# A change to a kernel

A Trainium2 kernel in raw Bass. Each change is traced through the code before it is run; then its result is given, and at the end why.

## The inputs

From the reference program:

~~~python
kernel_name = 'mk_macaron_d1_jaxref_r4_59a0f5'
~~~

The reference program's inputs, by name, type and shape:

~~~text
L0_attn_x: float32 [8, 1024, 256]
L0_attn_W: float32 [256, 256]
L0_attn_k_norm_w: float32 [16]
L0_attn_o_norm_w: float32 [256]
L0_attn_o_norm_b: float32 [256]
L0_attn_eta_raw: float32 [16]
L0_attn_lam_logit: float32 [16]
L0_ffn_wf: float32 [256, 256]
L0_ffn_uf: float32 [256, 256]
L0_ffn_bf: float32 [256]
L0_ffn_wi: float32 [256, 256]
L0_ffn_ui: float32 [256, 256]
L0_ffn_bi: float32 [256]
L0_ffn_wc: float32 [256, 256]
L0_ffn_uc: float32 [256, 256]
L0_ffn_bc: float32 [256]
L0_ffn_wo: float32 [256, 256]
L0_ffn_uo: float32 [256, 256]
L0_ffn_bo: float32 [256]
L0_ffn_in_c: float32 [256]
~~~

## The kernel

This version passes the check below. Parts that the changes do not touch are left out, as marked.

~~~python
from contextlib import ExitStack
import concourse.bass as bass
from concourse import mybir
F32 = mybir.dt.float32
I32 = mybir.dt.int32
ALU = mybir.AluOpType
ACT = mybir.ActivationFunctionType
AX = mybir.AxisListType
P = 128
B, L, D, H = 8, 1024, 256, 16
HD = D // H
KT = D // P
NB = L // P
C = 8
SUB = C // 2
CH = P // C
VH = HD // 2
LN_EPS = 1e-5
RMS_EPS = 1.1920928955078125e-07
MAGIC = float(0x5F3759DF)
EF_W = P * 2 * HD
KG_W = P * HD
ROW = EF_W + KG_W + P
WF, WI, WC, WO, WS, UF, UI, UC, UO = range(9)
class Link:
    def __init__(self, eng, sem, base):
        self.eng, self.sem, self.at = eng, sem, base
    def __call__(self, ins):
        ins.then_inc(self.sem, 1)
        self.at = self.at + 1
        return self.at
    def wait(self):
        self.eng.wait_ge(self.sem, self.at)
    def wait_pos(self):
        wait_pos(self.eng, self.sem, self.at)
RSQRT_OPS = 11
LN_OPS = RSQRT_OPS + 1
def rsqrt(eng, link, y, x, a, src, eps, scale, ops):
    for k in ops:
        if k == 0:
# ... lines 41 to 52 left out
class LayerNorm:
    def __init__(self, stats, unread, name, sem):
# ... lines 55 to 58 left out
        self.found, self.applied = sem(f"{name}_found"), sem(f"{name}_applied")
    def sums(self, act, n, src, tiles):
        def mean(b):
            act.activation(self.unread[:, b % 2, :], src[:, b, :], ACT.Copy, scale=-1.0 / D,
                           accum_out=self.neg_mean[:, b:b + 1]).then_inc(self.summed, 1)
        def distance(b):
            act.wait_ge(self.summed, 8 * n + b + 1)
            wait_pos(act, self.spread, 8 * n + b - 1)
            act.activation(self.unread[:, 2 + b % 2, :], src[:, b, :], ACT.Square, bias=self.neg_mean[:, b:b + 1],
                           accum_out=self.total[:, b:b + 1]).then_inc(self.spread, 1)
        if tiles[0] == 0:
            wait_pos(act, self.found, LN_OPS * n)
        wait_pos(act, self.summed, 8 * n + tiles[0])
        for b in tiles:
            mean(b)
            if b > tiles[0]:
                distance(b - 1)
        distance(tiles[-1])
    def coefficients(self, dve, n, ops=range(LN_OPS)):
        link = Link(dve, self.found, n * LN_OPS + ops[0])
        if ops[0] == 0:
            dve.wait_ge(self.spread, 8 * (n + 1))
            wait_pos(dve, self.applied, 8 * n)
        link.wait_pos()
        rsqrt(dve, link, self.rs, self.x, self.a, self.total, LN_EPS, 1.0 / D, [k for k in ops if k < RSQRT_OPS])
        if ops[-1] == RSQRT_OPS:
            link.wait()
            link(dve.tensor_tensor(self.nm, self.neg_mean, self.rs, ALU.mult))
    def coefficients_bn(self, dve, n, src, stats):
# ... lines 88 to 98 left out
        link(dve.scalar_tensor_tensor(out=self.nm, in0=stats[:, :, 6], scalar=-1.0, in1=self.rs,
                                      op0=ALU.mult, op1=ALU.mult))
    def apply(self, act, n, dst, src, tiles):
        act.wait_ge(self.found, (n + 1) * LN_OPS)
        for b in tiles:
            act.activation(dst[:, b, :], src[:, b, :], ACT.Identity, bias=self.nm[:, b:b + 1],
                           scale=self.rs[:, b:b + 1]).then_inc(self.applied, 1)
class Block:
# ... lines 107 to 109 left out
        self.real = not self.fixed or 0 <= self.n < NB
        self.landed = 16 * (u + 1) if self.fixed else 16 * u + 16
    def ahead(self, d):
        q = (self.p + d) % 2
        return Block(self.u + (self.p + d - q) // 2, q)
    @property
    def reuses(self):
        return not self.fixed or self.n >= 2
def wait_pos(eng, sem, value):
    if not isinstance(value, int) or value > 0:
        eng.wait_ge(sem, value)
def build(nc, x, weights, cols, rows, lanes, out):
    ctx = ExitStack()
    with ctx:
        def sb(name, shape):
            return ctx.enter_context(nc.sbuf_tensor(name, shape, F32))[:]
        def sem(name):
            return ctx.enter_context(nc.semaphore(name))
        x1_d = nc.dram_tensor("x1_scratch", (NB, P, B, D), F32).ap()
        efk_d = nc.dram_tensor("efk_scratch", (NB, P, ROW), F32).ap()
# ... lines 130 to 144 left out
        def rows_of(k):
            return io[:, k * B * D:(k + 1) * B * D].rearrange("p (b d) -> p b d", b=B)
        xn, xt = rows_of(0), [rows_of(3), rows_of(4)]
# ... lines 148 to 161 left out
        sums = prod_v[:, 0:CH * 2 * HD].rearrange("p (n w) -> p n w", w=2 * HD)
        def part(n, w=B * D):
            return area[:, n * B * D:n * B * D + w]
# ... lines 165 to 168 left out
        def alpha_of(buf):
            return buf[:, EF_W + KG_W:ROW]
        def diagonal(v, m):
            return v[:, :, m * C:m * C + (C - m - 1) * (C + 1) + 1:C + 1]
        ps = [ctx.enter_context(nc.psum_tensor(f"ps{k}", [P, 512], F32))[:] for k in range(8)]
# ... lines 174 to 177 left out
        GATES = [(w, u, j * D + m * P, m) for w, u, j in ((WF, UF, 0), (WI, UI, 1)) for m in range(KT)]
        CAND = [(WC, UC, m * P, m) for m in range(KT)]
        XMM = [(0, w, col, m, k) for w, _, col, m in GATES for k in range(KT)] + \
              [(1, w, col, m, k) for w, _, col, m in CAND for k in range(KT)]
        CMM = [(0, u, col, m, k) for _, u, col, m in GATES for k in range(KT)] + \
              [(1, u, col, m, k) for _, u, col, m in CAND for k in range(KT)]
        NX, FI = len(XMM), len(GATES) * KT
        class Ffn:
            def __init__(self, tag, tr_b, ct_b, h_b, freed):
# ... lines 187 to 193 left out
                self.h_read, self.h_act, self.x_done = sem(f"{tag}_h_read"), sem(f"{tag}_h_act"), sem(f"{tag}_x_done")
            def pe_front(self, pe, b, fills):
                for j in fills:
                    k, r = j // 2, j % 2
                    pe.wait_ge(self.ln.applied, 8 * b.n + 4 * r + 4)
                    if self.h_b[2] is self.tr_b[0]:
                        wait_pos(pe, self.h_read, 5 * (b.n - 1))
                    wait_pos(pe, self.xnT_done, 4 * b.n + j + 1 - len(self.tr_b))
                    for e in range(4):
                        mm = pe.transpose(self.tr_b[j % len(self.tr_b)][:, e * P:(e + 1) * P],
                                          xn[:, 4 * r + e, k * P:(k + 1) * P], ident)
                    mm.then_inc(self.tr_full, 1)
            def act_front(self, act, b, fills):
                for j in fills:
                    k, r = j // 2, j % 2
                    if j == 0 and b.reuses:
                        act.wait_ge(self.h_full, 4 * (b.n - 1))
                    act.wait_ge(self.tr_full, 4 * b.n + j + 1)
                    act.copy(xnT[b.p][:, k, 4 * r:4 * r + 4, :],
                             self.tr_b[j % len(self.tr_b)].rearrange("p (r c) -> p r c", r=4)).then_inc(self.xnT_done, 1)
            def act_apply(self, act, b, tiles):
                if tiles[0] == 0:
                    wait_pos(act, self.tr_full, 4 * b.n)
                self.ln.apply(act, b.n, xn, xt[b.p], tiles)
            def pe_step(self, pe, b, t, lo=0, hi=2 * NX):
                q = t % 2
                banks = (fi_b[q], g_b[q])
                full = (self.fi_full, self.g_full)
                for x in range(lo, hi):
                    if t == 0 and x >= NX:
                        break
                    g, w, col, m, k = (XMM + CMM)[x]
                    if x == 0:
                        if t == 0:
                            pe.wait_ge(self.xnT_done, 4 * (b.n + 1))
                        if t < 2:
                            wait_pos(pe, self.h_read, 5 * (b.n - 1) + self.freed[t])
                        else:
                            pe.wait_ge(self.fi_read, 8 * b.n + t - 1)
                    if x == FI and t > 0:
                        wait_pos(pe, self.g_read, 8 * b.n + t - 1)
                    if x == NX:
                        pe.wait_ge(self.c_done, 8 * b.n + t)
                    rhs = xnT[b.p][:, k, t, :] if x < NX else cst[:, k * P:(k + 1) * P]
                    mm = pe.matmul(banks[g][:, col:col + P], wt[:, w, k, m * P:(m + 1) * P], rhs,
                                   start=(x in (0, FI)), stop=(k == KT - 1 and (t == 0 or x >= NX)),
                                   skip_group_check=True)
                    last = x + (NX if t == 0 else 0)
                    if last in (NX + FI - 1, 2 * NX - 1):
                        mm.then_inc(full[g], 1)
            def act_step(self, act, b, t, parts=(0, 1)):
                q = t % 2
                bias = bias0 if t == 0 else colv
                if 0 in parts:
                    self.act_fi(act, b, t, q, bias)
                if 1 in parts:
                    act.wait_ge(self.g_full, 8 * b.n + t + 1)
                    for m in range(KT):
                        a = act.activation(gates[q][:, 2, m * P:(m + 1) * P], g_b[q][:, m * P:(m + 1) * P], ACT.Tanh,
                                           bias=bias[:, 2, m:m + 1])
                    a.then_inc(self.g_read, 1)
# ... lines 255 to 263 left out
            def dve_step(self, dve, b, t):
                q = t % 2
                dve.wait_ge(self.fi_read, 8 * b.n + t + 1)
                if t == 0:
                    for m in range(KT):
                        a = dve.tensor_scalar(fc[:, m * P:(m + 1) * P], gates[q][:, 0, m * P:(m + 1) * P],
                                              colv[:, 3, m:m + 1], None, ALU.mult)
                else:
                    dve.wait_ge(self.c_done, 8 * b.n + t)
                    a = dve.tensor_tensor(fc, gates[q][:, 0, :], cst, ALU.mult)
                a.then_inc(self.products, 1)
                dve.wait_ge(self.g_read, 8 * b.n + t + 1)
                dve.tensor_tensor(ig, gates[q][:, 1, :], gates[q][:, 2, :], ALU.mult).then_inc(self.products, 1)
                dve.wait_ge(self.products, 2 * (8 * b.n + t + 1))
                dve.tensor_tensor(cst, fc, ig, ALU.add).then_inc(self.c_done, 1)
            def pe_cterm(self, pe, b):
                pe.wait_ge(self.c_done, 8 * b.n + 8)
                for k in range(KT):
                    mm = pe.matmul(self.ct_b[:, 0:D], cst[:, k * P:(k + 1) * P], wt[:, UO, k, :],
                                   start=(k == 0), stop=(k == KT - 1))
                mm.then_inc(self.ct_full, 1)
            def pe_h(self, pe, b, j, e):
                if e == 0:
                    if j == 0:
                        pe.wait_ge(self.fi_read, 8 * b.n + 8)
                    if j == 2:
                        if self.h_b[2] is self.tr_b[0]:
                            pe.wait_ge(self.xnT_done, 4 * (b.n + (2 if b.ahead(1).real else 1)))
                        else:
                            pe.wait_ge(self.g_read, 8 * b.n + 8)
                for k in range(KT):
                    mm = pe.matmul(self.h_b[j][:, e * D:(e + 1) * D], xnT[b.p][:, k, 2 * j + e, :], wt[:, WO, k, :],
                                   start=(e == 0 and k == 0), stop=(k == KT - 1), skip_group_check=True)
                if e == 1:
                    mm.then_inc(self.h_full, 1)
            def dve_cterm(self, dve, b):
                dve.wait_ge(self.ct_full, b.n + 1)
                dve.tensor_tensor(cterm, self.ct_b[:, 0:D], rowv[:, 0, :], ALU.add).then_inc(self.h_read, 1)
            def dve_h(self, dve, b, j):
                dve.wait_ge(self.h_full, 4 * b.n + j + 1)
                dve.wait_ge(self.h_read, 5 * b.n + 1)
                wait_pos(dve, self.x_done, 4 * b.n + j - 1)
                dve.tensor_tensor(hs[j % 2], self.h_b[j].rearrange("p (e d) -> p e d", e=2),
                                  cterm.unsqueeze(1).to_broadcast([P, 2, D]), ALU.add).then_inc(self.h_read, 1)
            def act_h(self, act, b, j):
                act.wait_ge(self.h_read, 5 * b.n + j + 2)
                act.activation(hs[j % 2], hs[j % 2], ACT.Tanh).then_inc(self.h_act, 1)
            def dve_x(self, dve, b, j):
                dve.wait_ge(self.h_act, 4 * b.n + j + 1)
                v = xt[b.p][:, 2 * j:2 * j + 2, :]
                dve.scalar_tensor_tensor(out=v, in0=hs[j % 2], scalar=0.5, in1=v,
                                         op0=ALU.mult, op1=ALU.add).then_inc(self.x_done, 1)
# ... lines 316 to 328 left out
        MS_OPS = 1 + RSQRT_OPS
        PR = 16
        ALPHA, DOTS, INNER = 2, C, 2 * (SUB - 1)
        ROWS = 2 * SUB
        SOLVE = ALPHA + DOTS + INNER + ROWS + INNER
        FILLS = C - 1 + SUB
        def by_head(v):
            return v.rearrange("p (g d) -> p g d", d=HD)
# ... lines 337 to 352 left out
        def prep_pool(pool, b, slot):
            n = b.n
            if slot == 1:
                pool.wait_ge(ln2.applied, 8 * (n + 1))
                pool.tensor_tensor(xt[b.p], xt[b.p], rowv[:, 2:3, :].to_broadcast([P, B, D]), ALU.add).then_inc(xb_done, 1)
            elif slot == 3:
                pool.wait_ge(pr_full, PR * n + 4)
# ... lines 360 to 435 left out
        def solve_act(act, b, piece):
            n, p = b.n, b.p
            k4 = kl[p].rearrange("p (n i) d -> p n i d", i=C)
            if piece == "square":
                act.wait_ge(pr_read, PR * (n + 1))
                act.activation(efk[p][:, EF_W:EF_W + KG_W], part(4 + p), ACT.Square).then_inc(squared, 1)
            elif piece[0] == "ef":
                i = piece[1]
                act.activation(ef_of(efk[p])[:, :, i, 0:HD], k4[:, :, i, :], ACT.Copy,
                               scale=lam_p[:, i:i + 1]).then_inc(scaled, 1)
            elif piece[0] == "kg":
                i = piece[1]
                if i == 0:
                    act.wait_ge(solved, SOLVE * n + DOTS + 1)
                act.activation(kg_of(efk[p]).rearrange("p (n i) d -> p n i d", i=C)[:, :, i, :], k4[:, :, i, :],
                               ACT.Copy, scale=gk[:, i:i + 1]).then_inc(scaled, 1)
        def fill(n, g):
            v = prod_g[:, g % 2, :]
            if g < C - 1:
                v = v[:, 0:CH * (C - 1 - g) * HD].rearrange("p (n i d) -> p n i d", i=C - 1 - g, d=HD)
            else:
                v = v.rearrange("p (n j w) -> p n j w", j=SUB, w=2 * HD)
            return v, FILLS * n + g + 1
        def drained(n, g):
            return SOLVE * n + (g + 1 if g < C - 1 else DOTS + ALPHA + INNER + 2 * (g - C + 1) + 1)
        def solve_pool(pool, b, fills):
            n, p = b.n, b.p
            k4 = kl[p].rearrange("p (n i) d -> p n i d", i=C)
            for g in fills:
                if g == 0:
                    pool.wait_ge(pr_read, PR * (n + 1))
                if g < 2:
                    wait_pos(pool, solved, drained(n - 1, FILLS - 2 + (FILLS + g) % 2))
                elif g == C - 1:
                    pool.wait_ge(solved, SOLVE * n + ALPHA + DOTS + INNER)
                else:
                    pool.wait_ge(solved, drained(n, g - 2))
                v, _ = fill(n, g)
                if g < C - 1:
                    m = g + 1
                    pool.tensor_tensor(v, k4[:, :, m:C, :], k4[:, :, 0:C - m, :], ALU.mult).then_inc(prods_g, 1)
                else:
                    i = SUB + g - (C - 1)
                    pool.tensor_tensor(v, ef_of(efk[p])[:, :, 0:SUB, :],
                                       dots[:, :, i, 0:SUB].unsqueeze(3).to_broadcast([P, CH, SUB, 2 * HD]),
                                       ALU.mult).then_inc(prods_g, 1)
        def solve_dve(dve, b, piece):
# ... lines 483 to 485 left out
            if piece == "alpha":
# ... lines 487 to 490 left out
                link(dve.tensor_scalar(alpha_of(efk[p]), alpha_of(efk[p]), gl[:, 0:1], 1.0, ALU.mult, ALU.add))
            elif piece[0] == "dots":
                m = piece[1]
                v, there = fill(n, m - 1)
                dve.wait_ge(prods_g, there)
                dve.tensor_reduce(diagonal(dots.rearrange("p n i j -> p n (i j)"), m), v, AX.X, ALU.add).then_inc(solved, 1)
            elif piece == "scale":
                dve.wait_ge(solved, base + C - 1)
                dve.tensor_tensor(dots, dots, glt[:].unsqueeze(1).to_broadcast([P, CH, C, C]), ALU.mult).then_inc(solved, 1)
            elif piece[0] == "inner":
                _, half, j = piece
                link = Link(dve, solved, base + ALPHA + DOTS + half * (INNER + ROWS) + 2 * j)
                rows_i, at = SUB - 1 - j, SUB * half + j
                if (half, j) == (0, 0):
                    dve.wait_ge(scaled, 2 * C * n + C)
                link.wait()
                prod = prod_v[:, 0:rows_i * CH * 2 * HD].rearrange("p (n i w) -> p n i w", i=rows_i, w=2 * HD)
                link(dve.tensor_tensor(prod, ef[:, :, at:at + 1, :].to_broadcast([P, CH, rows_i, 2 * HD]),
                                       dots[:, :, at + 1:at + 1 + rows_i, at:at + 1].to_broadcast([P, CH, rows_i, 2 * HD]),
                                       ALU.mult))
                link.wait()
                v = ef[:, :, at + 1:at + 1 + rows_i, :]
                link(dve.tensor_tensor(v, v, prod, ALU.add))
            elif piece[0] == "row":
                i = piece[1]
                g = C - 1 + i - SUB
# ... lines 517 to 519 left out
                dve.wait_ge(prods_g, there)
                link(dve.tensor_reduce(sums, v.rearrange("p n j w -> p n w j"), AX.X, ALU.add))
                link.wait()
                link(dve.tensor_tensor(ef[:, :, i, :], ef[:, :, i, :], sums, ALU.add))
        e0_in = sem("p2_e0_in")
        LAST = Block(NB // 2 - 1, 1)
        POOL_FILLS = {0: (0, 1), 1: (2,), 2: (3, 4), 3: (5, 6), 6: (7, 8), 7: (9, 10)}
        ACT_PIECES = {0: ["square"] + [("ef", i) for i in range(C)], 6: [("kg", i) for i in range(C)]}
        DVE_PIECES = {1: [(3, ("inner", 1, 1)), (3, ("inner", 1, 2)), (2, ("dots", 1))],
# ... lines 529 to 534 left out
                      8: [(2, ("row", SUB + 3)), (2, ("inner", 1, 0))]}
        def blocks(count):
            return [Block(i // 2, i % 2) for i in range(count)]
        def first_sp(sp):
            for b in blocks(NB + 1):
                solved_b, freed = b.ahead(-2), b.ahead(-1)
                if not b.real:
                    sp.wait_ge(x_out[0], 16 * (NB // 2))
                    sp.wait_ge(e_out[0], 16)
                    sp.wait_ge(ff.h_full, 4 * NB)
                    sp.dma_start(lane_buf(Block(0, 0)), efk_d[0]).then_inc(e0_in, 16)
                if freed.real:
                    sp.wait_ge(xb_done, freed.n + 1)
                    sp.dma_start(x1_d[freed.n], xt[freed.p]).then_inc(x_out[freed.p], 16)
                    if freed.ahead(2).real:
                        sp.wait_ge(x_out[freed.p], freed.landed)
                        sp.dma_start(xt[freed.p], x_v[freed.n + 2]).then_inc(x_in[freed.p], 16)
                if solved_b.real and b.real:
                    store_lanes(sp, solved_b)
        def store_lanes(sp, b):
# ... lines 555 to 557 left out
        def first_dve(dve):
            for b in blocks(NB):
                for t in range(9):
                    if t < 8 and b.real:
                        ff.dve_step(dve, b, t)
                    if t == 0 and b.ahead(-1).real:
                        for j in (2, 3):
                            ff.dve_h(dve, b.ahead(-1), j)
                        for j in (2, 3):
                            ff.dve_x(dve, b.ahead(-1), j)
                    if b.ahead(-1).real:
                        prep_dve(dve, b.ahead(-1), t)
                    if b.real and b.ahead(1).real and t == 6:
                        ff.ln.coefficients(dve, b.n + 1)
                    if t == 8:
                        ff.dve_cterm(dve, b)
                        for j in (0, 1):
                            ff.dve_h(dve, b, j)
                        for j in (0, 1):
                            ff.dve_x(dve, b, j)
                    for behind, piece in DVE_PIECES.get(t, ()):
                        if b.ahead(-behind).real:
                            solve_dve(dve, b.ahead(-behind), piece)
            for j in (2, 3):
                ff.dve_h(dve, LAST, j)
            for j in (2, 3):
                ff.dve_x(dve, LAST, j)
            prep_dve(dve, LAST, 0)
            for j in (1, 2):
# ... lines 587 to 592 left out
        def first_pool(pool):
            for b in blocks(NB):
                for t in range(8):
                    if b.ahead(-1).real:
                        prep_pool(pool, b.ahead(-1), t)
                    if b.ahead(-2).real:
                        solve_pool(pool, b.ahead(-2), POOL_FILLS.get(t, ()))
            solve_pool(pool, LAST.ahead(-1), (0, 1))
            prep_pool(pool, LAST, 1)
            prep_pool(pool, LAST, 3)
            solve_pool(pool, LAST.ahead(-1), (2,))
            prep_pool(pool, LAST, 5)
            solve_pool(pool, LAST.ahead(-1), range(3, C - 1))
        def first_pe(pe):
            for b in blocks(NB + 1):
                for t in range(8):
                    if b.real:
                        ff.pe_step(pe, b, t)
                    if t == 0 and b.ahead(-1).real:
                        for j in (2, 3):
                            for e in range(2):
                                ff.pe_h(pe, b.ahead(-1), j, e)
                    if b.ahead(-1).real:
                        prep_pe(pe, b.ahead(-1), t)
                if b.real:
                    for e in range(2):
                        ff.pe_h(pe, b, 0, e)
                    ff.pe_cterm(pe, b)
                    for e in range(2):
                        ff.pe_h(pe, b, 1, e)
                    if b.ahead(1).real:
                        ff.pe_front(pe, b.ahead(1), range(4))
        def act_norm(act, b, tiles):
            if tiles[0] == 0:
                act.wait_ge(x_in[b.p], b.landed)
            ff.ln.sums(act, b.n, xt[b.p], tiles)
        def first_act(act):
            for b in blocks(NB + 1):
                for t in range(8):
                    if b.real:
                        ff.act_step(act, b, t)
                    if t == 0 and b.ahead(-1).real:
                        for j in (2, 3):
                            ff.act_h(act, b.ahead(-1), j)
                    if b.ahead(-1).real:
                        prep_act(act, b.ahead(-1), t)
                    if b.ahead(-2).real:
                        for piece in ACT_PIECES.get(t, ()) if b.real or t == 0 else ():
                            solve_act(act, b.ahead(-2), piece)
                    if b.real and b.ahead(1).real:
                        if t in (4, 5):
                            act_norm(act, b.ahead(1), range(4 * (t - 4), 4 * (t - 4) + 4))
                        if t == 7:
                            ff.act_apply(act, b.ahead(1), range(8))
                if b.real:
                    if b.ahead(1).real:
                        ff.act_front(act, b.ahead(1), range(4))
                    for j in (0, 1):
                        ff.act_h(act, b, j)
        st_b, py_b = ps[4:6], ps[7]
        fg = Ffn("f2", [ps[6]], py_b, [fi_b[0], fi_b[1], g_b[0], g_b[1]], (4, 5))
        e_in, x1_in, o_out = by_turns("p2_e_in"), by_turns("p2_x1_in"), by_turns("p2_out")
        def lane_buf(b):
            return io[:, 0:ROW] if b.fixed and b.n == 0 else efk[1 - b.p]
        def lanes_in(b):
            if b.fixed and b.n == 0:
                return e0_in, 16
            return e_in[1 - b.p], b.ahead(-1).landed
        ln3 = LayerNorm(stats_buf[1], prod_g[:, 0, 0:4 * D].rearrange("p (k d) -> p k d", d=D), "p2_ln", sem)
        p_done, r_done, f_done, v_raw, v_done, s_kept, s_full, y_done = (
            sem(f"p2_{k}") for k in ("p_done", "r_done", "f_done", "v_raw", "v_done", "s_kept", "s_full", "y_done"))
        yt_full, yt_read, post_done = (sem(f"p2_{k}") for k in ("yt_full", "yt_read", "post_done"))
        PW = C * HD * (HD + 1)
        prods = area[:, 0:PW].rearrange("p (j v d) -> p j v d", j=C, d=HD + 1)
        at = PW
        vout = [area[:, at + h * C * P:at + (h + 1) * C * P].rearrange("p (j c) -> p j c", j=C) for h in range(2)]
        at += 2 * C * P
        kept = [area[:, at + h * P:at + (h + 1) * P] for h in range(2)]
        at += 2 * P
        wrow = [area[:, at + p * KG_W:at + (p + 1) * KG_W] for p in range(2)]
        wb = [w.rearrange("p (n j v) -> p n j v", j=C, v=HD) for w in wrow]
        at += 2 * KG_W
        ytok = area[:, at:at + B * D]
        yb = ytok.rearrange("p (b d) -> p b d", b=B)
        SLOTS = 4 * CH
        STEP = 7
        H0 = 8 * STEP
        A_LAG, D_LAG = (0, 1), 2
        def steps_of(j):
            return slice(SUB * j, SUB * (j + 1))
        def delta_dve(dve, b, ch, h, j):
            c, cols_h = CH * b.n + ch, slice(VH * h, VH * (h + 1))
            if j == 0:
                if (ch, h) == (0, 0):
                    dve.wait_ge(*lanes_in(b))
                    if b.fixed and b.n == 1:
                        dve.wait_ge(scaled, 2 * C * (NB - 1))
                dve.wait_ge(s_full, 2 * c + h + 1)
                dve.tensor_tensor(prods[:, :, cols_h, 0:HD],
                                  st_b[h][:, 0:P].rearrange("p (v d) -> p v d", d=HD).unsqueeze(1).to_broadcast([P, C, VH, HD]),
                                  ef_of(lane_buf(b))[:, ch, :, 0:HD].unsqueeze(2).to_broadcast([P, C, VH, HD]), ALU.mult) \
                   .then_inc(p_done, 1)
                dve.wait_ge(f_done, 2 * c + h + 1)
                dve.wait_ge(p_done, 2 * c + h + 1)
            dve.tensor_reduce(wb[b.p][:, ch, steps_of(j), cols_h], prods[:, steps_of(j), cols_h, :],
                              AX.X, ALU.add).then_inc(r_done, 1)
        def delta_pool(pool, b, ch, h, j):
            c = CH * b.n + ch
            kg = kg_of(lane_buf(b)).rearrange("p (n i) d -> p n i d", i=C)[:, ch]
            pool.wait_ge(r_done, 4 * c + 2 * h + j + 1)
            pool.tensor_tensor(vout[h][:, steps_of(j), :].rearrange("p j (v d) -> p j v d", d=HD),
                               kg[:, steps_of(j), :].unsqueeze(2).to_broadcast([P, SUB, VH, HD]),
# ... lines 705 to 710 left out
        def copy_f(act, b, ch, h):
            c, cols_h = CH * b.n + ch, slice(VH * h, VH * (h + 1))
            if (ch, h) == (0, 0):
                act.wait_ge(*lanes_in(b))
                if b.fixed and b.n == 0:
                    act.wait_ge(pr_full, PR * NB)
                if b.reuses:
                    act.wait_ge(yt_full, 4 * (b.n - 1))
            wait_pos(act, r_done, 4 * (c - 1) + 2 * h + 2)
            act.copy(prods[:, :, cols_h, HD:HD + 1].rearrange("p j v o -> p j (v o)"),
                     ef_of(lane_buf(b))[:, ch, :, HD + VH * h:HD + VH * (h + 1)]).then_inc(f_done, 1)
        def delta_act(act, b, ch, h, j):
            c = CH * b.n + ch
            if j == 0:
                act.wait_ge(p_done, 2 * c + h + 1)
                act.activation(kept[h], st_b[h][:, 0:P], ACT.Copy, scale=lam_p[:, C - 1:C]).then_inc(s_kept, 1)
                if h == 0:
                    copy_f(act, b, ch, 1)
                elif ch + 1 < CH:
                    copy_f(act, b, ch + 1, 0)
                elif b.ahead(1).real:
                    copy_f(act, b.ahead(1), 0, 0)
        def delta_pe(pe, b, ch, h, j):
            c = CH * b.n + ch
            if j == 0:
                pe.wait_ge(s_kept, 2 * c + h + 1)
                pe.wait_ge(v_raw, 2 * c + h + 1)
                for i in range(1, SUB):
                    pe.matmul(st_b[h][:, 0:P], ident, vout[h][:, i, :], start=(i == 1), stop=False)
            else:
                pe.wait_ge(v_done, 4 * c + 2 * h + 1)
                for i in range(SUB, C):
                    pe.matmul(st_b[h][:, 0:P], ident, vout[h][:, i, :], start=False, stop=False)
                pe.wait_ge(v_done, 4 * c + 2 * h + 2)
                pe.matmul(st_b[h][:, 0:P], ident, vout[h][:, 0, :], start=False, stop=True).then_inc(s_full, 1)
        def post_dve(dve, b, s):
            if s in (0, 1):
                if s == 0:
                    dve.wait_ge(r_done, 4 * CH * (b.n + 1))
                    dve.wait_ge(v_done, 4 * CH * (b.n + 1))
                rows_s = slice(s * P // 2, (s + 1) * P // 2)
                v = by_head(wrow[b.p])[:, rows_s, :]
                dve.tensor_tensor(v, v, alpha_of(lane_buf(b))[:, rows_s].unsqueeze(2).to_broadcast([P, P // 2, HD]), ALU.mult) \
                   .then_inc(y_done, 1)
            for ln, first in ((ln3, 21), (fg.ln, 45)):
                if first <= s < first + LN_OPS // 2:
                    ln.coefficients(dve, b.n, range(2 * (s - first), 2 * (s - first) + 2))
        def post_pool(pool, b, s):
            n, p = b.n, b.p
            if 28 <= s < 36:
                r = s - 28
                pool.wait_ge(ln3.applied, 8 * n + r + 1)
                pool.tensor_tensor(yb[:, r, :], yb[:, r, :], rowv[:, 1, :], ALU.mult).then_inc(post_done, 1)
            if 36 <= s < 44:
                r = s - 36
                if r == 0:
                    pool.wait_ge(x1_in[p], b.landed)
                pool.wait_ge(post_done, 16 * n + r + 1)
                pool.tensor_tensor(xt[p][:, r, :], xt[p][:, r, :], yb[:, r, :], ALU.add).then_inc(post_done, 1)
        def post_pe(pe, b, s):
            if s in (3, 5, 8, 11):
                j = (3, 5, 8, 11).index(s)
                if j == 0:
                    pe.wait_ge(y_done, 2 * (b.n + 1))
                    if b.fixed and b.n == 0:
                        pe.wait_ge(pr_read, PR * NB)
                    wait_pos(pe, fg.h_read, 5 * (b.n - 2) + 1)
                wait_pos(pe, yt_read, 4 * b.n + j)
                v = wrow[b.p].rearrange("p (t v) -> p v t", v=HD)
                for e in range(4):
                    mm = pe.transpose(py_b[:, e * P:(e + 1) * P], v[:, 4 * j + e, :], ident)
                mm.then_inc(yt_full, 1)
            if 59 <= s < 63:
                fg.pe_front(pe, b, range(s - 59, s - 58))
        def post_act(act, b, s):
            if s in (4, 6, 9, 12):
                j = (4, 6, 9, 12).index(s)
                wait_pos(act, post_done, 16 * b.n)
                if b.fixed and b.n == 0:
                    act.wait_ge(solved, SOLVE * NB)
                act.wait_ge(yt_full, 4 * b.n + j + 1)
                act.copy(ytok.rearrange("p (g v) -> p v g", v=HD)[:, 4 * j:4 * j + 4, :],
                         py_b.rearrange("p (e g) -> p e g", e=4)).then_inc(yt_read, 1)
            if 13 <= s < 21:
                if s == 13:
                    act.wait_ge(yt_read, 4 * (b.n + 1))
                ln3.sums(act, b.n, yb, range(s - 13, s - 12))
            if 27 <= s < 35:
                ln3.apply(act, b.n, yb, yb, range(s - 27, s - 26))
            if 37 <= s < 45:
                act.wait_ge(post_done, 16 * b.n + 8 + (s - 37) + 1)
                if b.fixed and b.n == 0:
                    act.wait_ge(ff.ln.spread, 8 * NB)
                fg.ln.sums(act, b.n, xt[b.p], range(s - 37, s - 36))
            if 51 <= s < 59:
                fg.act_apply(act, b, range(s - 51, s - 50))
            if 60 <= s < 64:
                fg.act_front(act, b, range(s - 60, s - 59))
        def ffn_pe(pe, b, s):
            if s < H0:
                t, k = s // STEP, s % STEP
                if b.fixed and (b.n, s) == (0, 0):
                    pe.wait_ge(ff.h_read, 5 * NB)
                    pe.wait_ge(ff.g_read, 8 * NB)
                fg.pe_step(pe, b, t, 2 * NX * k // STEP, 2 * NX * (k + 1) // STEP)
            else:
                k = s - H0
                if k == 3:
                    fg.pe_cterm(pe, b)
                fg.pe_h(pe, b, k // 2, k % 2)
        def ffn_act(act, b, s):
            if b.fixed and (b.n, s) == (0, 0):
                act.wait_ge(ff.c_done, 8 * NB)
            for part in (0, 1):
                if STEP <= s - A_LAG[part] <= H0 and (s - A_LAG[part]) % STEP == 0:
                    fg.act_step(act, b, (s - A_LAG[part]) // STEP - 1, (part,))
            if s in (H0 + 5, H0 + 6, H0 + 7):
                fg.act_h(act, b, s - H0 - 5)
        def ffn_dve(dve, b, s):
            if b.fixed and (b.n, s) == (0, 0):
                dve.wait_ge(ff.x_done, 4 * NB)
                dve.wait_ge(ff.ct_full, NB)
            if STEP <= s - D_LAG <= H0 and (s - D_LAG) % STEP == 0:
                fg.dve_step(dve, b, (s - D_LAG) // STEP - 1)
            if s == H0 + 4:
                fg.dve_cterm(dve, b)
                fg.dve_h(dve, b, 0)
            if s == H0 + 5:
                fg.dve_h(dve, b, 1)
            if s == H0 + 6:
                fg.dve_x(dve, b, 0)
                fg.dve_h(dve, b, 2)
        def rest_act(act, b, s):
            if s == 1:
                fg.act_h(act, b, 3)
        def rest_dve(dve, b, s):
            if s == 0:
                fg.dve_x(dve, b, 1)
                fg.dve_h(dve, b, 3)
            if s in (1, 2):
                fg.dve_x(dve, b, s + 1)
        def slots(eng, delta, post, ffn, rest=None, solve=None):
            for b in blocks(NB + 3):
                for s in range(SLOTS):
                    if b.real:
                        delta(eng, b, s // 4, (s // 2) % 2, s % 2)
                    if solve and b.n == 0:
                        for behind, piece in LAST_PIECES[solve].get(s, ()):
                            if solve == "dve":
                                solve_dve(eng, LAST.ahead(-behind), piece)
                            elif solve == "act":
                                solve_act(eng, LAST.ahead(-behind), piece)
                            else:
                                solve_pool(eng, LAST.ahead(-behind), (piece,))
                    if rest and b.ahead(-3).real:
                        rest(eng, b.ahead(-3), s)
                    if post and b.ahead(-1).real:
                        post(eng, b.ahead(-1), s)
                    if ffn and b.ahead(-2).real:
                        ffn(eng, b.ahead(-2), s)
        def spread(pieces, at, step):
            return {at + step * k: [v] for k, v in enumerate(pieces)}
        LAST_PIECES = {
            "act": {0: [(1, ("kg", i)) for i in range(C)], 4: [(0, "square")]} |
                   spread([(0, ("ef", i)) for i in range(C)], 5, 1) |
                   spread([(0, ("kg", i)) for i in range(C)], 36, 1),
            "pool": spread([(1, g) for g in range(C - 1, FILLS)] + [(0, g) for g in range(C - 1)], 0, 3) |
                    spread([(0, g) for g in range(C - 1, FILLS)], 39, 3),
            "dve": spread([(1, ("row", SUB + k)) for k in range(SUB)], 3, 3) |
                   spread([(0, ("dots", m)) for m in range(1, C - 1)], 17, 3) |
                   {13: [(1, ("inner", 1, 0))], 14: [(1, ("inner", 1, 1))], 15: [(1, ("inner", 1, 2))],
                    33: [(0, ("dots", C - 1)), (0, "scale")], 34: [(0, "alpha")],
                    35: [(0, ("inner", 0, 0))], 36: [(0, ("inner", 0, 1))], 37: [(0, ("inner", 0, 2))]} |
                   spread([(0, ("row", SUB + k)) for k in range(SUB)], 42, 3) |
                   spread([(0, ("inner", 1, j)) for j in range(SUB - 1)], 53, 2),
        }
        w_in, v_in, id_z, id_d, cs, ca, cu, cb = (sem(f"set_{s}") for s in
                                                  ("w_in", "v_in", "id_zero", "ident", "vec", "act", "uc", "gc"))
        with nc.Block() as block:
            @block.sync
            def _(sp):
                for p in range(2):
                    sp.dma_start(xt[p], x_v[p]).then_inc(x_in[p], 16)
                sp.dma_start(colv[:], cols).then_inc(v_in, 16)
                sp.dma_start(lanev[:], lanes).then_inc(v_in, 16)
                sp.dma_start(rowv[:], rows.rearrange("(o r) d -> o r d", o=1).to_broadcast([P, 4, D])).then_inc(v_in, 16)
                for w in range(9):
                    sp.dma_start(wt[:, w], weights[w].rearrange("(k p) m -> p k m", p=P)).then_inc(w_in, 16)
            @block.gpsimd
            def _(pool):
                nc.gpsimd.memset(ident[:], 0.0).then_inc(id_z, 1)
                pool.wait_ge(id_z, 1)
                nc.gpsimd.affine_select(out=ident[:], in_=ident[:], compare_op=ALU.not_equal, fill=1.0, base=0,
                                        pattern=[[-1, P]], channel_multiplier=1).then_inc(id_d, 1)
            @block.scalar
            def _(act):
                act.wait_ge(v_in, 48)
                nc.scalar.activation(sc[:, 0:1], lanev[:, 0:1], ACT.Sigmoid).then_inc(ca, 1)
                nc.scalar.activation(sc[:, 1:2], lanev[:, 1:2], ACT.Tanh).then_inc(ca, 1)
                act_norm(act, Block(0, 0), range(8))
                ff.act_apply(act, Block(0, 0), range(8))
                ff.act_front(act, Block(0, 0), range(4))
            @block.tensor
            def _(pe):
                pe.wait_ge(w_in, 16 * 9)
                pe.wait_ge(v_in, 48)
                for g, u in enumerate((UF, UI, UC)):
                    for m in range(KT):
                        for k in range(KT):
                            mm = pe.matmul(ps[0][:, g * KT + m:g * KT + m + 1], wt[:, u, k, m * P:(m + 1) * P],
                                           colv[:, 3, k:k + 1], start=(k == 0), stop=(k == KT - 1))
                mm.then_inc(cu, 1)
                pe.wait_ge(id_d, 1)
                ff.pe_front(pe, Block(0, 0), range(4))
            @block.vector
            def _(dve):
                link = Link(dve, cs, 0)
                dve.wait_ge(ca, 2)
                link(dve.tensor_scalar(sc[:, 2:3], sc[:, 0:1], -1.0 / HD, 1.0 / HD, ALU.mult, ALU.add))
                link(dve.tensor_copy(lam_p[:, 0:1], sc[:, 0:1]))
                link.wait()
                link(dve.tensor_tensor(gk[:, C - 1:C], sc[:, 2:3], sc[:, 1:2], ALU.mult))
                link.wait()
                link(dve.tensor_copy(gl[:, 0:1], gk[:, C - 1:C]))
                for i in range(1, C):
                    link(dve.tensor_tensor(lam_p[:, i:i + 1], lam_p[:, i - 1:i], sc[:, 0:1], ALU.mult))
                    link(dve.tensor_tensor(gk[:, C - 1 - i:C - i], gk[:, C - i:C - i + 1], sc[:, 0:1], ALU.mult))
                    link.wait()
                    link(dve.tensor_copy(gl[:, i:i + 1], gk[:, C - 1 - i:C - i]))
                link(dve.memset(glt[:], 0.0))
                link(dve.memset(dots, 0.0))
                link.wait()
                for m in range(1, C):
                    link(dve.tensor_copy(diagonal(glt[:].rearrange("p i j -> p (i j)").unsqueeze(1), m),
                                         gl[:, m:m + 1].unsqueeze(2).to_broadcast([P, 1, C - m])))
                ff.ln.coefficients(dve, 0)
                dve.wait_ge(cu, 1)
                link(dve.tensor_tensor(bias0[:], ps[0][:, 0:3 * KT].rearrange("p (g m) -> p g m", m=KT),
                                       colv[:, 0:3, :], ALU.add))
        with nc.Block() as block:
            @block.sync
            def _(sp):
                first_sp(sp)
                sp.wait_ge(x_out[1], 16 * (NB // 2))
                sp.dma_start(xt[1], x1_d[1]).then_inc(x1_in[1], 16)
                store_lanes(sp, LAST.ahead(-1))
                sp.wait_ge(e_out[0], 16 * (NB // 2))
                sp.wait_ge(e_out[1], 16)
                sp.dma_start(efk[0], efk_d[1]).then_inc(e_in[0], 16)
                store_lanes(sp, LAST)
                sp.wait_ge(e_out[1], 16 * (NB // 2))
                sp.dma_start(efk[1], efk_d[2]).then_inc(e_in[1], 16)
                sp.wait_ge(y_done, 2)
                sp.dma_start(xt[0], x1_d[0]).then_inc(x1_in[0], 16)
                for b in blocks(NB + 3)[2:]:
                    nxt, left = b.ahead(1), b.ahead(-3)
                    if nxt.real:
                        sp.wait_ge(y_done, 2 * b.n)
                        sp.dma_start(lane_buf(nxt), efk_d[nxt.n]).then_inc(lanes_in(nxt)[0], 16)
                    if left.real:
                        sp.wait_ge(fg.x_done, 4 * (left.n + 1))
                        sp.dma_start(out_v[left.n], xt[left.p]).then_inc(o_out[left.p], 16)
                        if left.ahead(2).real:
                            sp.wait_ge(o_out[left.p], left.landed)
                            sp.dma_start(xt[left.p], x1_d[left.n + 2]).then_inc(x1_in[left.p], 16)
                for p in range(2):
                    sp.wait_ge(o_out[p], 16 * (NB // 2))
            @block.vector
            def _(dve):
                first_dve(dve)
                dve.wait_ge(ff.h_read, 5 * NB)
                for h in range(2):
                    dve.memset(st_b[h][:, 0:P], 0.0).then_inc(s_full, 1)
                slots(dve, delta_dve, post_dve, ffn_dve, rest_dve, "dve")
            @block.gpsimd
            def _(pool):
                first_pool(pool)
                slots(pool, delta_pool, post_pool, None, None, "pool")
            @block.scalar
            def _(act):
                first_act(act)
                copy_f(act, Block(0, 0), 0, 0)
                slots(act, delta_act, post_act, ffn_act, rest_act, "act")
            @block.tensor
            def _(pe):
                first_pe(pe)
                slots(pe, delta_pe, post_pe, ffn_pe)
def kernel(**a):
    import numpy as np
    import concourse.bacc as bacc
    from concourse.bass_utils import run_bass_kernel_spmd
    g = {k: np.asarray(v) for k, v in a.items()}
    f = "L0_ffn_"
    names = [f + "wf", f + "wi", f + "wc", f + "wo", "L0_attn_W", f + "uf", f + "ui", f + "uc", f + "uo"]
    arrays = {
        "x": np.ascontiguousarray(g["L0_attn_x"]),
        "weights": np.ascontiguousarray(np.stack([g[n].T for n in names])),
        "cols": np.ascontiguousarray(np.stack([g[f + n].reshape(KT, P) for n in ("bf", "bi", "bc", "in_c")])
                                     .transpose(2, 0, 1)),
        "rows": np.ascontiguousarray(np.stack([g[f + "bo"], g["L0_attn_o_norm_w"], g["L0_attn_o_norm_b"],
                                               np.tile(g["L0_attn_k_norm_w"], H)])),
        "lanes": np.ascontiguousarray(np.stack([np.tile(g["L0_attn_lam_logit"], B),
                                                np.tile(g["L0_attn_eta_raw"], B)]).T),
    }
    nc = bacc.Bacc("TRN2", target_bir_lowering=False, num_devices=1)
    args = [nc.dram_tensor(k, v.shape, mybir.dt.from_np(v.dtype), kind="ExternalInput").ap()
            for k, v in arrays.items()]
    out = nc.dram_tensor("out_0", (B, L, D), F32, kind="ExternalOutput").ap()
# ... lines 1019 to 1022 left out
~~~

## The check

Each version is built for the chip and then run in the instruction-level simulator with its race detector on. The run must end, and the outputs must be finite and agree with the reference within bounds. A version can fail by a data race, a semaphore race, a deadlock, NaN or inf, wrong values, a read of memory that it has not written, or a refusal by the build. The simulator fills memory that was never written with NaN and refuses most reads of bytes that still belong to an earlier tile.

## Change 1, to the kernel above

~~~diff
--- before.py
+++ after.py
@@ -677,6 +677,19 @@
         SLOTS = 4 * CH
         STEP = 7
         H0 = 8 * STEP
+        TAIL = 2
+        PER = 3
+        AT_TURN = 2
+        AT_SUMS = AT_TURN + 5
+        AT_NORM = AT_SUMS + 8
+        AT_APPLY = AT_NORM + LN_OPS // PER
+        AT_MUL = AT_APPLY + 1
+        AT_ADD = AT_MUL + 8
+        AT_SUMS2 = AT_ADD + 1
+        AT_NORM2 = AT_SUMS2 + 8
+        AT_APPLY2 = AT_NORM2 + LN_OPS // PER
+        AT_FRONT = AT_APPLY2 + 3
+        AT_FFN = AT_FRONT + 5
         A_LAG, D_LAG = (0, 1), 2
         def steps_of(j):
             return slice(SUB * j, SUB * (j + 1))
@@ -752,24 +765,24 @@
                 v = by_head(wrow[b.p])[:, rows_s, :]
                 dve.tensor_tensor(v, v, alpha_of(lane_buf(b))[:, rows_s].unsqueeze(2).to_broadcast([P, P // 2, HD]), ALU.mult) \
                    .then_inc(y_done, 1)
-            for ln, first in ((ln3, 21), (fg.ln, 45)):
-                if first <= s < first + LN_OPS // 2:
-                    ln.coefficients(dve, b.n, range(2 * (s - first), 2 * (s - first) + 2))
+            for ln, first in ((ln3, AT_NORM), (fg.ln, AT_NORM2)):
+                if first <= s < first + LN_OPS // PER:
+                    ln.coefficients(dve, b.n, range(PER * (s - first), PER * (s - first) + PER))
         def post_pool(pool, b, s):
             n, p = b.n, b.p
-            if 28 <= s < 36:
-                r = s - 28
+            if AT_MUL <= s < AT_MUL + 8:
+                r = s - AT_MUL
                 pool.wait_ge(ln3.applied, 8 * n + r + 1)
                 pool.tensor_tensor(yb[:, r, :], yb[:, r, :], rowv[:, 1, :], ALU.mult).then_inc(post_done, 1)
-            if 36 <= s < 44:
-                r = s - 36
+            if AT_ADD <= s < AT_ADD + 8:
+                r = s - AT_ADD
                 if r == 0:
                     pool.wait_ge(x1_in[p], b.landed)
                 pool.wait_ge(post_done, 16 * n + r + 1)
                 pool.tensor_tensor(xt[p][:, r, :], xt[p][:, r, :], yb[:, r, :], ALU.add).then_inc(post_done, 1)
         def post_pe(pe, b, s):
-            if s in (3, 5, 8, 11):
-                j = (3, 5, 8, 11).index(s)
+            if AT_TURN <= s < AT_TURN + 4:
+                j = s - AT_TURN
                 if j == 0:
                     pe.wait_ge(y_done, 2 * (b.n + 1))
                     if b.fixed and b.n == 0:
@@ -780,32 +793,32 @@
                 for e in range(4):
                     mm = pe.transpose(py_b[:, e * P:(e + 1) * P], v[:, 4 * j + e, :], ident)
                 mm.then_inc(yt_full, 1)
-            if 59 <= s < 63:
-                fg.pe_front(pe, b, range(s - 59, s - 58))
+            if AT_FRONT <= s < AT_FRONT + 4:
+                fg.pe_front(pe, b, range(s - AT_FRONT, s - AT_FRONT + 1))
         def post_act(act, b, s):
-            if s in (4, 6, 9, 12):
-                j = (4, 6, 9, 12).index(s)
+            if AT_TURN < s <= AT_TURN + 4:
+                j = s - AT_TURN - 1
                 wait_pos(act, post_done, 16 * b.n)
                 if b.fixed and b.n == 0:
                     act.wait_ge(solved, SOLVE * NB)
                 act.wait_ge(yt_full, 4 * b.n + j + 1)
                 act.copy(ytok.rearrange("p (g v) -> p v g", v=HD)[:, 4 * j:4 * j + 4, :],
                          py_b.rearrange("p (e g) -> p e g", e=4)).then_inc(yt_read, 1)
-            if 13 <= s < 21:
-                if s == 13:
+            if AT_SUMS <= s < AT_SUMS + 8:
+                if s == AT_SUMS:
                     act.wait_ge(yt_read, 4 * (b.n + 1))
-                ln3.sums(act, b.n, yb, range(s - 13, s - 12))
-            if 27 <= s < 35:
-                ln3.apply(act, b.n, yb, yb, range(s - 27, s - 26))
-            if 37 <= s < 45:
-                act.wait_ge(post_done, 16 * b.n + 8 + (s - 37) + 1)
+                ln3.sums(act, b.n, yb, range(s - AT_SUMS, s - AT_SUMS + 1))
+            if AT_APPLY <= s < AT_APPLY + 4:
+                ln3.apply(act, b.n, yb, yb, range(2 * (s - AT_APPLY), 2 * (s - AT_APPLY) + 2))
+            if AT_SUMS2 <= s < AT_SUMS2 + 8:
+                act.wait_ge(post_done, 16 * b.n + 8 + (s - AT_SUMS2) + 1)
                 if b.fixed and b.n == 0:
                     act.wait_ge(ff.ln.spread, 8 * NB)
-                fg.ln.sums(act, b.n, xt[b.p], range(s - 37, s - 36))
-            if 51 <= s < 59:
-                fg.act_apply(act, b, range(s - 51, s - 50))
-            if 60 <= s < 64:
-                fg.act_front(act, b, range(s - 60, s - 59))
+                fg.ln.sums(act, b.n, xt[b.p], range(s - AT_SUMS2, s - AT_SUMS2 + 1))
+            if AT_APPLY2 <= s < AT_APPLY2 + 4:
+                fg.act_apply(act, b, range(2 * (s - AT_APPLY2), 2 * (s - AT_APPLY2) + 2))
+            if AT_FRONT < s <= AT_FRONT + 4:
+                fg.act_front(act, b, range(s - AT_FRONT - 1, s - AT_FRONT))
         def ffn_pe(pe, b, s):
             if s < H0:
                 t, k = s // STEP, s % STEP
@@ -813,9 +826,11 @@
                     pe.wait_ge(ff.h_read, 5 * NB)
                     pe.wait_ge(ff.g_read, 8 * NB)
                 fg.pe_step(pe, b, t, 2 * NX * k // STEP, 2 * NX * (k + 1) // STEP)
-            else:
+            elif s < H0 + 8:
                 k = s - H0
                 if k == 3:
+                    if b.ahead(1).real:
+                        pe.wait_ge(yt_read, 4 * (b.n + 2))
                     fg.pe_cterm(pe, b)
                 fg.pe_h(pe, b, k // 2, k % 2)
         def ffn_act(act, b, s):
@@ -824,7 +839,7 @@
             for part in (0, 1):
                 if STEP <= s - A_LAG[part] <= H0 and (s - A_LAG[part]) % STEP == 0:
                     fg.act_step(act, b, (s - A_LAG[part]) // STEP - 1, (part,))
-            if s in (H0 + 5, H0 + 6, H0 + 7):
+            if H0 + 5 <= s < H0 + 9:
                 fg.act_h(act, b, s - H0 - 5)
         def ffn_dve(dve, b, s):
             if b.fixed and (b.n, s) == (0, 0):
@@ -834,23 +849,12 @@
                 fg.dve_step(dve, b, (s - D_LAG) // STEP - 1)
             if s == H0 + 4:
                 fg.dve_cterm(dve, b)
-                fg.dve_h(dve, b, 0)
-            if s == H0 + 5:
-                fg.dve_h(dve, b, 1)
-            if s == H0 + 6:
-                fg.dve_x(dve, b, 0)
-                fg.dve_h(dve, b, 2)
-        def rest_act(act, b, s):
-            if s == 1:
-                fg.act_h(act, b, 3)
-        def rest_dve(dve, b, s):
-            if s == 0:
-                fg.dve_x(dve, b, 1)
-                fg.dve_h(dve, b, 3)
-            if s in (1, 2):
-                fg.dve_x(dve, b, s + 1)
-        def slots(eng, delta, post, ffn, rest=None, solve=None):
-            for b in blocks(NB + 3):
+            if H0 + 4 <= s < H0 + 8:
+                fg.dve_h(dve, b, s - H0 - 4)
+            if H0 + 6 <= s < H0 + 10:
+                fg.dve_x(dve, b, s - H0 - 6)
+        def slots(eng, delta, post, ffn, solve=None):
+            for b in blocks(NB + 2):
                 for s in range(SLOTS):
                     if b.real:
                         delta(eng, b, s // 4, (s // 2) % 2, s % 2)
@@ -862,12 +866,13 @@
                                 solve_act(eng, LAST.ahead(-behind), piece)
                             else:
                                 solve_pool(eng, LAST.ahead(-behind), (piece,))
-                    if rest and b.ahead(-3).real:
-                        rest(eng, b.ahead(-3), s)
                     if post and b.ahead(-1).real:
                         post(eng, b.ahead(-1), s)
-                    if ffn and b.ahead(-2).real:
-                        ffn(eng, b.ahead(-2), s)
+                    if ffn:
+                        for behind in (2, 1):
+                            at = s - AT_FFN + SLOTS * (behind - 1)
+                            if b.ahead(-behind).real and 0 <= at < SLOTS + TAIL:
+                                ffn(eng, b.ahead(-behind), at)
         def spread(pieces, at, step):
             return {at + step * k: [v] for k, v in enumerate(pieces)}
         LAST_PIECES = {
@@ -962,8 +967,8 @@
                 sp.dma_start(efk[1], efk_d[2]).then_inc(e_in[1], 16)
                 sp.wait_ge(y_done, 2)
                 sp.dma_start(xt[0], x1_d[0]).then_inc(x1_in[0], 16)
-                for b in blocks(NB + 3)[2:]:
-                    nxt, left = b.ahead(1), b.ahead(-3)
+                for b in blocks(NB + 2)[2:]:
+                    nxt, left = b.ahead(1), b.ahead(-2)
                     if nxt.real:
                         sp.wait_ge(y_done, 2 * b.n)
                         sp.dma_start(lane_buf(nxt), efk_d[nxt.n]).then_inc(lanes_in(nxt)[0], 16)
@@ -981,16 +986,16 @@
                 dve.wait_ge(ff.h_read, 5 * NB)
                 for h in range(2):
                     dve.memset(st_b[h][:, 0:P], 0.0).then_inc(s_full, 1)
-                slots(dve, delta_dve, post_dve, ffn_dve, rest_dve, "dve")
+                slots(dve, delta_dve, post_dve, ffn_dve, "dve")
             @block.gpsimd
             def _(pool):
                 first_pool(pool)
-                slots(pool, delta_pool, post_pool, None, None, "pool")
+                slots(pool, delta_pool, post_pool, None, "pool")
             @block.scalar
             def _(act):
                 first_act(act)
                 copy_f(act, Block(0, 0), 0, 0)
-                slots(act, delta_act, post_act, ffn_act, rest_act, "act")
+                slots(act, delta_act, post_act, ffn_act, "act")
             @block.tensor
             def _(pe):
                 first_pe(pe)
~~~

### Trace

1. The diff in order.
   - New constants. With SLOTS=64 and LN_OPS=12 they give AT_TURN 2, AT_SUMS 7, AT_NORM 15, AT_APPLY 19, AT_MUL 20, AT_ADD 28, AT_SUMS2 29, AT_NORM2 37, AT_APPLY2 41, AT_FRONT 44, AT_FFN 49.
   - `post_dve`: three coefficient ops per slot instead of two (`found`).
   - `post_pool`, `post_pe`, `post_act`: same bodies at earlier slots (`ytok`, `py_b`=ps[7], ps[6], `xt`, `xn`, `yt_full`, `yt_read`, `post_done`).
   - `ffn_pe`: bounded at H0+8=64, with a new wait on `yt_read` before `pe_cterm`.
   - `ffn_act`: all four `act_h` at 61..64.
   - `ffn_dve`: `dve_h` at 60..63 and `dve_x` at 62..65. `rest_act` and `rest_dve` are gone.
   - `slots`: NB+2 blocks; the ffn runs at offset 49 and spans two blocks.
   - SP: `left = b.ahead(-2)`. The calls drop one argument.

2. Coefficients. Chunks are range(0,3), (3,6), (6,9), (9,12). The link base is `n * LN_OPS + ops[0]`: 0, 3, 6, 9, and each chunk starts with `link.wait_pos()`. The last chunk gives `rsqrt` ops 9 and 10, then `link.wait()` and op 11. The body of `rsqrt` is left out. Phase one already passes it all eleven ops in one call, so several ops per call is a used form. Slots 15..18 end before `apply` at 19, which waits `found` at (n+1)*12.

3. Does the denser post stage still follow its own chain? Turns: PE at 2..5, ACT copies at 3..6, each waiting `yt_full` at 4n+j+1, while PE waits `yt_read` at 4n+j. Sums at 7..14 wait `yt_read` at 4(n+1). Apply handles tiles 0-1, 2-3, 4-5, 6-7 at 19..22, and Pool multiplies at 20..27 on `applied` at 8n+r+1. The adds at 28..35 wait `post_done` at 16n+r+1. Sums2 at 29..36 wait 16n+8+r+1. Each wait names a count whose producer stands in an earlier slot, or earlier in a queue that does not depend on the waiter. Closed by those counts.

4. The ffn window. In `slots`, `at = s - AT_FFN + SLOTS * (behind - 1)`. For behind 1: s=49 gives 0, s=63 gives 14. For behind 2: s=0 gives 15, s=48 gives 63, s=50 gives 65; s=51 gives 66 and is excluded. Positions 0..65 are each visited once. At s=49 and 50 both blocks run, with behind 2 first, so 64 and 65 of the older block precede 0 and 1 of the next. The local `at` shadows the outer layout offset only inside `slots`. The last block, n=7, ends in block 9 of blocks(10), so NB+2 suffices.

5. Bank ps[7] is shared by turning and the cterm. Block n's `pe_cterm` falls at position 59, which is block n+2, s=44. Block n+1's turning is in that same block n+2, s=2..5, and the added wait `4 * (b.n + 2)` covers all four copies of it. Block n+2's turning in block n+3 waits `fg.h_read` at 5*(n+2-2)+1 = 5n+1, which is the cterm read of block n. Can the added wait block PE for ever? Its copies are ACT's at s=3..6, long before. Closed.

6. Banks of the h outputs. The next ffn starts at block n+2, s=49, after `pe_h` ends at position 63, s=48. For block n+1, t=0 waits `h_read` at 5n+4, and t=1 waits 5n+5. With cterm as increment 1 and h0..h3 as 2..5, those are h2 and h3 read, which frees fi_b[0]/g_b[0] and then fi_b[1]/g_b[1]. Closed, provided DVE supplies the reads.

7. Does DVE supply them? The new lines are
   `if H0 + 4 <= s < H0 + 8: fg.dve_h(dve, b, s - H0 - 4)` followed by
   `if H0 + 6 <= s < H0 + 10: fg.dve_x(dve, b, s - H0 - 6)`.
   The DVE order for block 0 is therefore: 60: cterm, h0; 61: h1; 62: h2, x0; 63: h3, x1; 64: x2; 65: x3. The removed code at H0+6 issued `dve_x(dve, b, 0)` and then `dve_h(dve, b, 2)`. The order is reversed.

8. Is that order tolerated by the waits? `dve_h` holds `wait_pos(dve, self.x_done, 4 * b.n + j - 1)`, since `hs[j % 2]` is reused.
   - j=0, n=0: value -1, skipped.
   - j=1: value 0, skipped.
   - j=2: value 1, so `dve.wait_ge(fg.x_done, 1)`.
   The only printed increment of that semaphore is in `dve_x`, `.then_inc(self.x_done, 1)`. The first `fg.dve_x` is x0 of block 0, issued on DVE after h2. The tag "f2" gives `fg` its own semaphore, so phase one's 32 counts on `ff.x_done` do not help.

9. Could another engine raise it, or could DVE pass over the wait? `dve_x` is called only from DVE code, and SP, the other printed user of `fg.x_done`, only waits on it. The Trainium skill's PSUM page states that the VectorE queue is strict FIFO, so x0 cannot overtake the stalled h2. The wait is on DVE's own later instruction: in block 2, at position 62, s=47, DVE stops. For a middle block, n=3, j=2 would need 13 while the earlier three blocks supply 12, so the shape is the same everywhere.

10. Spread of the stall. `fg.h_read` stays at 3 (cterm, h0, h1). ACT's `act_h` j=2 at position 63 needs 4. PE's t=0 of block 1 needs 4. SP's store of block 0 needs `fg.x_done` at 4. All wait on DVE.

11. Does anything fail before that point? Up to block 2, s=47:
    - The xn write at block 1, s=41 follows `y_done` through turning, sums and norm. `post_dve` at s=0 waited `r_done` and `v_done`, so the io lanes of block 0 are no longer read.
    - `xt[0]` loads after `y_done` 2, and Pool's add waits `x1_in`.
    - ffn at 0 still carries the phase-one waits on `h_read`, `g_read`, `c_done`, `x_done` and `ct_full`.
    - ps[6] is guarded by `xnT_done`.
    - xnT of block 1 goes to buffer p=1 at block 2, s=45..48, while block 0 uses p=0.
    - `act_step` of block 0 ends at position 57, before `act_h`.
    No unordered pair appears on the printed lines. Bodies such as `delta_pool` and the middle of `solve_dve` are left out and not altered.

12. Weighing. The retiming of banks, norms and buffers closes. The reversed h2/x0 order on DVE does not: `x_done` must reach 1 before the only instruction that raises it can issue. This holds on every schedule, independent of timing. The forecast is a hang in the second phase, at the first block's ffn.

Verdict before the run: it deadlocks (chance of passing: 2 in 100).

### Result

The version deadlocked.

~~~text
DeadlockException: Deadlock detected!
simulate(): machine quiescent with 22 timeline(s) still parked — deadlock:
  core 0 I-15555: parked on SemWait { wait: SyncWait { sync_type: semaphore, id: 175, ant_name: Some("p2_s_kept"), wait_mode: sem_ge_imm, wait_value: Some(89), wait_reg: None }, receive_overhead_ns: 12 }
  core 0 I-2967: parked on SemWait { wait: SyncWait { sync_type: semaphore, id: 158, ant_name: Some("f2_x_done"), wait_mode: sem_ge_imm, wait_value: Some(1), wait_reg: None }, receive_overhead_ns: 7 }
  core 0 I-325: parked on SemWait { wait: SyncWait { sync_type: semaphore, id: 158, ant_name: Some("f2_x_done"), wait_mode: sem_ge_imm, wait_value: Some(4), wait_reg: None }, receive_overhead_ns: 0 }
  core 0 I-5834: parked on SemWait { wait: SyncWait { sync_type: semaphore, id: 171, ant_name: Some("p2_r_done"), wait_mode: sem_ge_imm, wait_value: Some(177), wait_reg: None }, receive_overhead_ns: 35 }
  core 0 I-9467: parked on SemWait { wait: SyncWait { sync_type: semaphore, id: 170, ant_name: Some("p2_p_done"), wait_mode: sem_ge_imm, wait_value: Some(89), wait_reg: None }, receive_overhead_ns: 8 }
[cut]
~~~

## Trying a fix

Steps 7 to 9 found this fault: I-2967, parked on `f2_x_done` at 1, matches `dve_h` j=2 placed before `dve_x` j=0. I-325, at 4, matches SP's store. The message is cut. The repair must issue `dve_x` first within each slot.

~~~diff
--- before.py
+++ after.py
@@ -850,8 +850,8 @@
             if s == H0 + 4:
                 fg.dve_cterm(dve, b)
+            if H0 + 6 <= s < H0 + 10:
+                fg.dve_x(dve, b, s - H0 - 6)
             if H0 + 4 <= s < H0 + 8:
                 fg.dve_h(dve, b, s - H0 - 4)
-            if H0 + 6 <= s < H0 + 10:
-                fg.dve_x(dve, b, s - H0 - 6)
         def slots(eng, delta, post, ffn, solve=None):
             for b in blocks(NB + 2):
~~~

The DVE order becomes cterm, h0; h1; x0, h2; x1, h3; x2; x3. Thus h2 finds `x_done` at 4n+1 and h3 at 4n+2. ACT's `act_h` 0 to 3 at 61 to 64 precede x0 to x3 at 62 to 65, so `h_act` closes too. No count or space changes. The stall hid everything after block 2, slot 47, and left-out aliases such as those of `hs` or `unread` could still show a race; the printed guards make that unlikely. Chance of passing: 88 in 100.

The patched version passed the check.

The run confirms that DVE now passes h2 and that the retimed second phase ends with right values and no reported race; the patched version was not run on a chip. The patch cures the fault: x0 stands before h2 and x1 before h3, with every wait kept. It gives up no part of the change. The forecast's remark on aliases of `hs` or `unread` was a guess at left-out lines, and the run showed no such race.

## Why change 1 failed

The deciding rule comes from the code: one in-order queue must not wait on a count that only its own later instruction raises. The Trainium skill's page on PSUM says VectorE's queue is strict FIFO, so a chip would hang as well (not run). Before the change, the code at H0 + 6 issued x0 ahead of h2, and `rest_dve` issued x1 ahead of h3.

The trace in hindsight. The forecast was right. Step 8 decided it, finding that h2 needs `x_done` 1 while x0 stands after it; step 9 added the FIFO rule and the place, block 2, s = 47. Step 1 is false in "same bodies at earlier slots": the two layer norms now apply two tiles per slot, where the old code applied one; step 3 has the right pairs. Step 10 names true needs of 4; the message shows SP's, while ACT and PE parked before reaching theirs, at the `delta_act` and `delta_pe` waits of s = 48. The patched version settles that DVE passes h2 and, for the simulator, that the retimed turning, norms and banks hold. Steps 2 and 11 rested partly on the left-out bodies of `rsqrt`, `delta_pool` and `solve_dve`.

To carry over. When a change regroups calls on one engine into ranges, list the new issue order per slot and check that every wait on a semaphore which only that same engine raises comes after the instructions whose increments the awaited count needs.
